# A change to a kernel

A Trainium2 kernel in Tile. Each change is traced through the code before it is run; then its result is given, and at the end why.

## The inputs

From the reference program:

~~~python
kernel_name = 'mk_xattn_ffn_d4_seqx_r4_9437e5'
~~~

The reference program's inputs, by name, type and shape:

~~~text
x: float32 [16, 256, 256]
ctx_1024: float32 [16, 256, 256]
mask_BxS2_ik0: int32 [16, 256]
L0_xattn_Wq: float32 [256, 256]
L0_xattn_Wk: float32 [256, 256]
L0_xattn_Wv: float32 [256, 256]
L0_ffn_Wg: float32 [8, 256]
L0_ffn_ln_scale: float32 [8, 256]
L0_ffn_ln_bias: float32 [8, 256]
L0_ffn_W1: float32 [8, 256, 64]
L0_ffn_b1: float32 [8, 64]
L0_ffn_W2: float32 [8, 64, 256]
L0_ffn_b2: float32 [8, 256]
L1_xattn_w_q: float32 [256, 256]
L1_xattn_w_kv: float32 [256, 512]
L1_xattn_w_proj: float32 [256, 256]
L1_xattn_b_proj: float32 [256]
L1_xattn_g_x: float32 [256]
L1_xattn_b_x: float32 [256]
L1_xattn_g_kv: float32 [256]
L1_xattn_b_kv: float32 [256]
L1_ffn_Wg: float32 [256, 16]
L1_ffn_W1: float32 [16, 256, 1024]
L1_ffn_A1: float32 [16, 256, 16]
L1_ffn_B1: float32 [16, 16, 1024]
L1_ffn_W2: float32 [16, 1024, 256]
L1_ffn_A2: float32 [16, 1024, 16]
L1_ffn_B2: float32 [16, 16, 256]
L2_xattn_Wq: float32 [256, 256]
L2_xattn_bq: float32 [256]
L2_xattn_Wk: float32 [256, 256]
L2_xattn_bk: float32 [256]
L2_xattn_Wv: float32 [256, 256]
L2_xattn_bv: float32 [256]
L2_xattn_Wo: float32 [256, 256]
L2_xattn_bo: float32 [256]
L2_ffn_ln1_w: float32 [256]
L2_ffn_c_attn_w: float32 [256, 768]
L2_ffn_c_proj_w: float32 [256, 256]
L2_ffn_ln2_w: float32 [256]
L2_ffn_router_w: float32 [256, 8]
L2_ffn_w1: float32 [256, 4096]
L2_ffn_w2: float32 [4096, 256]
L3_xattn_g1: float32 [256]
L3_xattn_b1: float32 [256]
L3_xattn_g2: float32 [256]
L3_xattn_b2: float32 [256]
L3_xattn_Wq: float32 [256, 512]
L3_xattn_Wkv: float32 [256, 1024]
L3_xattn_Wout: float32 [512, 256]
L3_xattn_bout: float32 [256]
L3_ffn_weight: float32 [256, 256]
L3_ffn_bias: float32 [256]
~~~

## The kernel

This version passes the check below. Parts that the changes do not touch are left out, as marked.

~~~python
from contextlib import ExitStack, contextmanager
import ml_dtypes
import numpy as np
import concourse.bass as bass
import concourse.tile as tile
from concourse import bass_isa, mybir
F32 = mybir.dt.float32
BF16 = mybir.dt.bfloat16
BF = ml_dtypes.bfloat16
I32 = mybir.dt.int32
U32 = mybir.dt.uint32
# ... lines 12 to 17 stand in the diff
S = 256
D = 256
NI = S // P
NC = D // P
# ... lines 22 to 24 left out
MASK_FILL = -1e9
# ... lines 26 to 28 left out
def bcast(ap, axis, n):
    ap = ap.unsqueeze(axis)
    shape = list(ap.shape)
    shape[axis] = n
    return ap.to_broadcast(shape)
FILL_ROW = 8
HN, HD = 8, 64
VC, QR = HD + 2, HD + 1
class Stack:
    def __init__(self, ctx, tc, aps):
        self.ctx, self.tc, self.nc, self.a = ctx, tc, tc.nc, aps
        pool = lambda name, bufs, **kw: ctx.enter_context(tc.tile_pool(name=name, bufs=bufs, **kw))
        self.keep = pool("keep", 1)
        self.aw = pool("aw", 1)
        self.small = pool("small", 2)
# ... lines 44 to 49 stand in the diff
    @contextmanager
    def psum(self, big, out, one):
        with ExitStack() as ctx:
            pool = lambda name, bufs: ctx.enter_context(
                self.tc.tile_pool(name=self.name(name), bufs=bufs, space=bass.MemoryType.PSUM)
            )
            self.ps_big, self.ps_o, self.ps_1 = pool("ps_big", big), pool("ps_o", out), pool("ps_1", one)
            yield
    def tile(self, pool, shape, tag, dtype=F32):
        return pool.tile(shape, dtype, tag=tag, name=self.name(tag))
# ... lines 60 to 81 stand in the diff
        for b in range(first, behind):
            t = self.tile(self.keep, [P, NI, D], f"x{b}")
            nc.sync.dma_start(t, self.a["x"][b].rearrange("(i p) d -> p i d", p=P))
            self.x.append(t)
    def context(self, pool, b):
        t = self.tile(pool, [P, NI, D], "ctx")
        self.nc.sync.dma_start(t, self.a["ctx_1024"][b].rearrange("(i p) d -> p i d", p=P))
        return t
    def column(self, pool, key, n):
# ... lines 91 to 93 left out
    def row(self, pool, key, n=D):
# ... lines 95 to 97 left out
    def row_all(self, pool, key, n=D):
# ... lines 99 to 105 left out
    def mean_var(self, pool, src, tag):
        nc = self.nc
        st = self.tile(pool, [P, NI, nc.vector.BN_STATS_DIM], tag + "st")
        mv = self.tile(pool, [P, NI, nc.vector.BN_AGGR_DIM], tag + "mv")
        for i in range(NI):
            nc.vector.bn_stats(st[:, i, :], src[:, i, :])
            nc.vector.bn_aggr(mv[:, i, :], st[:, i, :])
        return mv
    def rstd(self, pool, mv, tag, twice=False):
        nc = self.nc
        t = self.tile(pool, [P, NI], tag + "ve")
        r = self.tile(pool, [P, NI], tag + "r")
        if twice:
            nc.gpsimd.tensor_scalar(t, mv[:, :, 1], 1.0 + EPS, EPS * EPS, ALU.mult, ALU.add)
        else:
            nc.gpsimd.tensor_scalar(t, mv[:, :, 1], EPS, None, ALU.add)
        nc.gpsimd.tensor_tensor(r, t, self.mhalf, ALU.pow)
        return r
    def centred(self, pool, src, mv, r, tag):
        t = self.tile(pool, [P, NI, D], tag)
        for i in range(NI):
            self.nc.vector.tensor_scalar(
                t[:, i, :], src[:, i, :], mv[:, i, 0:1], r[:, i : i + 1], ALU.subtract, ALU.mult
            )
        return t
    def transposed(self, src, dst, scale=None, shift=None):
        nc = self.nc
        ps = self.tile(self.ps_1, [P, NC, S], "ps1")
        for c in range(NC):
            for i in range(NI):
                nc.tensor.transpose(
                    ps[:, c, i * P : (i + 1) * P], src[:, i, c * P : (c + 1) * P], self.ident
                )
        if scale is None:
            nc.scalar.copy(dst, ps)
            return
        for c in range(NC):
            nc.scalar.activation(
# ... lines 144 to 202 stand in the diff
                if we:
# ... lines 204 to 262 stand in the diff
        k = self.tile(three, [P, 2, S], "k")
        w["q"], w["k"] = (q, qo), k
        ps = self.channels(wq, xT)
        if q_add is not None:
            nc.vector.tensor_tensor(q, ps, bcast(q_add, 2, S), ALU.add)
            nc.vector.tensor_scalar(qo, q, self.odd, None, ALU.mult)
        elif relu:
            nc.vector.tensor_scalar(q, ps, 0.0, None, ALU.max)
            nc.vector.tensor_scalar(qo, ps, 0.0, self.odd, ALU.max, ALU.mult)
# ... lines 272 to 275 left out
        ps = self.channels(wk, cT)
# ... lines 277 to 286 left out
        ps = self.tile(self.ps_1, [P, NI, D], "ps1")
# ... lines 288 to 294 left out
        part = ps.rearrange("p i (h d) -> p i h d", h=16)
# ... lines 296 to 308 left out
        ps = self.tile(self.ps_1, [P, 2, S], "ps1")
# ... lines 310 to 315 left out
    def scores(self, we, wm, s, causal, masked, scale):
        nc = self.nc
        t, e, jj = s // 4, s // 2 % 2, s % 2
        rows = lambda j: slice(32 * j, 32 * j + (32 if e else 16))
# ... lines 320 to 324 left out
        for i in range(NI):
            at = slice(i * P, (i + 1) * P)
            for u in range(2):
# ... lines 328 to 342 left out
                if we:
                    j = 2 * jj + u
                    sel = self.sel[:, e, :] if not masked else we["fill"][:, e, at]
# ... lines 346 to 357 left out
        if we:
# ... lines 359 to 362 left out
            else:
                for i in range(NI):
# ... lines 365 to 368 left out
                    nc.gpsimd.affine_select(
                        out=diag, in_=diag, pattern=[[0, 2], [1, P]], base=0,
                        channel_multiplier=-1, compare_op=ALU.is_ge, fill=0.0,
                    )
        if wm:
            into = wm["max"][:, t, :, e, 2 * (1 - jj) : 2 * (1 - jj) + 2].rearrange("p i u -> p u i")
            if causal:
                for i in range(NI):
                    nc.vector.tensor_reduce(
                        into[:, :, i], pm[:, :, i, 0 : (i + 1) * P], AX.X, ALU.max, negate=True
                    )
# ... lines 380 to 401 stand in the diff
        nc = self.nc
        t, e = divmod(g, 2)
        if e == 0:
            w["po", t] = self.tile(self.ps_o, [P, 2, S], "pso")
        po = w["po", t]
        for i in range(NI):
            lo = i * P if causal else 0
# ... lines 409 to 418 left out
    def quotients(self, w, t):
        nc = self.nc
        if t == 0:
            w["o"] = self.tile(self.att1, [P, NI, D], "o")
        ps = self.tile(self.ps_1, [P, NI, 2, P], "ps1")
        for i in range(NI):
            for e in range(2):
                nc.tensor.transpose(ps[:, i, e, :], w["uT", t][:, e, i * P : (i + 1) * P], self.ident)
        ps = ps.rearrange("p i e (j r) -> p i (e j) r", r=32)
        inv = self.tile(self.small, [P, NI, 8], "inv")
# ... lines 429 to 468 stand in the diff
            )
        nc.gpsimd.tensor_scalar(keep, keep, -1.0, 1.0, ALU.mult, ALU.add)
        return keep, fill
    def weights16(self, name, out=True):
        keys = ("wq", "wk", "wv") + (("wo",) if out else ())
        return {k: self.matrix(self.aw, self.a[name + k], k, D) for k in keys}
    def attention64(self, **how):
        nc, tc = self.nc, self.tc
        with ExitStack() as ctx:
            one = ctx.enter_context(tc.tile_pool(name=self.name("a1"), bufs=1))
            self.att = ctx.enter_context(tc.tile_pool(name=self.name("a2"), bufs=2))
            ctx.enter_context(self.psum(2, 2, 2))
            self.ready.standing(one)
            standing = []
# ... lines 483 to 490 left out
            work = [{} for _ in range(B)]
            for _ in self.front(0, work[0], standing[0], **how):
                pass
            for b in range(B):
                steps = [self.back(b, work[b], standing[b % 2], **how)]
                if b + 1 < B:
                    ahead = self.front(b + 1, work[b + 1], standing[(b + 1) % 2], **how)
                    steps += [ahead, ahead]
                while steps:
                    steps = [g for g in steps if next(g, self) is not self]
    def front(self, b, work, standing, *, wq, wk, wv, scale, q_scale, q_shift, kv_scale, kv_shift, **_):
# ... lines 502 to 508 stand in the diff
        self.transposed(xn, xT, q_scale, q_shift)
        yield
        cmv = self.mean_var(two, cn, "c")
        cn = self.centred(two, cn, cmv, self.rstd(two, cmv, "c"), "xn")
        cT = self.tile(two, [P, NC, S], "cT")
        self.transposed(cn, cT, kv_scale, kv_shift)
        yield
        q_aug = self.tile(two, [QR, HN, S], "q")
# ... lines 517 to 519 left out
                ps = self.tile(self.ps_1, [P, 2, S], "ps1")
# ... lines 521 to 536 left out
            ps = self.tile(self.ps_1, [P, HN * HD], "ps1")
# ... lines 538 to 557 left out
            ps = self.tile(self.ps_1, [P, 2, S], "ps1")
# ... lines 559 to 565 left out
    def back(self, b, work, standing, *, wo, o_add, **_):
        nc, two, xs = self.nc, self.att, self.x[b]
# ... lines 568 to 580 left out
        def times_v(h, pT):
# ... lines 582 to 587 left out
            oT = self.tile(two, [VC, 2, S], "uT")
            nc.scalar.copy(oT, po[0:VC])
            ps = self.tile(self.ps_1, [P, NI, 2, VC], "ps1")
# ... lines 591 to 596 left out
        before = None
# ... lines 598 to 607 left out
        oT = self.tile(two, [P, nk, S], "oT")
        for c in range(0, nk, 2):
            ps = self.tile(self.ps_1, [P, 2, S], "ps1")
# ... lines 611 to 617 left out
        ps = self.tile(self.ps_1, [P, NI, D], "ps1")
# ... lines 619 to 626 left out
    def weights64(self, pool, name):
        load = lambda src, tag: self.matrix(pool, src, tag, D)
# ... lines 629 to 632 left out
    def norm_block(self, pool, xnT, k, twice=False, scale=None):
        for half in range(2):
            xs = self.x[2 * k + half]
            mv = self.mean_var(pool, xs, "x")
            xn = self.centred(pool, xs, mv, self.rstd(pool, mv, "x", twice), "xn")
            self.transposed(xn, xnT[:, :, half * S : (half + 1) * S], scale)
    def layer0(self):
# ... lines 640 to 648 stand in the diff
                for c in range(NC):
                    nc.sync.dma_start(w1[:, c], a["L0_w1"][:, c * P : (c + 1) * P, :].rearrange("e p h -> p e h"))
                ls, lb = self.tile(one, [P, NC, 8], "ls"), self.tile(one, [P, NC, 8], "lb")
                nc.sync.dma_start(ls, a["L0_ls"].rearrange("(c p) e -> p c e", p=P))
                nc.sync.dma_start(lb, a["L0_lb"].rearrange("(c p) e -> p c e", p=P))
                b1 = self.row(one, "L0_b1", 512)
                nc.sync.dma_start(r.w2[0:64], a["L0_w2"].rearrange("e h d -> h e d"))
                nc.sync.dma_start(r.w2[64:65], a["L0_b2"])
                for c in range(NC):
                    nc.vector.tensor_tensor(
                        r.w1.rearrange("p e c h -> p c e h")[:, c], w1[:, c], bcast(ls[:, c], 2, 64), ALU.mult
                    )
                ps = self.tile(self.ps_1, [1, 512], "ps1")
                for e in range(8):
                    for c in range(NC):
                        nc.tensor.matmul(
                            ps[:, e * 64 : (e + 1) * 64], lb[:, c, e : e + 1], w1[:, c, e, :],
                            start=c == 0, stop=c == NC - 1,
                        )
# ... lines 668 to 692 stand in the diff
                    a1, b1 = self.tile(lora, [16, D], "a1"), self.tile(lora, [16, 512], "b1")
                    nc.sync.dma_start(a1, a["L1_a1t"][e])
                    nc.sync.dma_start(b1, a["L1_b1"][e, :, at])
                    for c in range(NC):
                        ps = self.tile(self.ps_1, [P, 512], "ps1")
                        nc.tensor.matmul(ps, a1[:, c * P : (c + 1) * P], b1, start=True, stop=True)
                        into = r.w1[:, e, c, at]
                        nc.vector.tensor_tensor(into, ps, into, ALU.add)
                def second():
                    a2, b2 = self.tile(lora, [16, 512], "a2"), self.tile(lora, [16, D], "b2")
                    nc.sync.dma_start(a2, a["L1_a2t"][e, :, at])
                    nc.sync.dma_start(b2, a["L1_b2"][e])
                    for f in range(0, 4, 2):
                        ps = self.tile(self.ps_1, [P, 2, D], "ps1")
                        for u in range(2):
                            nc.tensor.matmul(ps[:, u, :], a2[:, (f + u) * P : (f + u + 1) * P], b2, start=True, stop=True)
                        into = r.w2[:, e, 4 * half + f : 4 * half + f + 2, :]
                        nc.vector.tensor_tensor(into, ps, into, ALU.add)
# ... lines 711 to 728 stand in the diff
                v_add=self.row_all(own, "L2_bv"), o_add=self.row_all(own, "L2_bo"), **w,
            )
    def layer2_ffn(self):
        nc, tc, a = self.nc, self.tc, self.a
        with ExitStack() as ctx:
            own = ctx.enter_context(tc.tile_pool(name="l2", bufs=1))
            w = self.weights16("L2f_")
            ln1 = self.column(own, "L2f_ln1", 2)
# ... lines 737 to 749 stand in the diff
            self.attention16(
                own=True, causal=True, scale=0.25, q_twice=True, q_scale=ln1, inner=True, after=after, **w
            )
            r.experts(AF.Gelu)
    def layer3_attention(self):
        with self.tc.tile_pool(name="l3w", bufs=2) as pool, self.tc.tile_pool(name="l3", bufs=1) as own:
            w = self.weights64(pool, "L3_")
            col = lambda key: self.column(own, key, 2)
            self.attention64(
                scale=0.125, q_scale=col("L3_g1"), q_shift=col("L3_b1"), kv_scale=col("L3_g2"),
                kv_shift=col("L3_b2"), o_add=self.row(own, "L3_bo"), **w,
# ... lines 761 to 784 left out
    def layer3_ffn(self, out):
        nc, tc = self.nc, self.tc
        with ExitStack() as ctx:
            one = ctx.enter_context(tc.tile_pool(name="q1", bufs=1))
            two = ctx.enter_context(tc.tile_pool(name="q2", bufs=2))
# ... lines 790 to 795 left out
            wq = self.tile(one, [P, NC, D], "wq8", BF16)
# ... lines 797 to 813 left out
            for n in range(NB):
                xq = self.tile(two, [P, NC, BLK], "xq8", BF16)
                self.fp8_rounded(two, xnTs[n], xs8, xq, BLK)
                for half in range(2):
                    b = 2 * n + half
                    ps = self.tile(self.ps_1, [P, NI, D], "ps1")
                    for i in range(NI):
                        at = half * S + i * P
                        for c in range(NC):
                            nc.tensor.matmul(
                                ps[:, i, :], xq[:, c, at : at + P], wq[:, c, :], start=c == 0, stop=c == NC - 1
                            )
                    o = self.tile(two, [P, NI, D], "o16", BF16)
                    nc.vector.scalar_tensor_tensor(o, ps, back, bcast(bias, 1, NI), ALU.mult, ALU.add)
# ... lines 828 to 833 stand in the diff
        self.layer0()
        self.layer1()
        self.layer2_attention()
# ... lines 837 to 839 left out
class Routed:
    rows = B * S
    region = rows + P
    most = 132
    def __init__(self, stack, pool, *, e, k, run, hidden, gate, tag, scale=None):
        self.s, self.nc = stack, stack.nc
        self.e, self.k, self.run, self.hidden, self.scale = e, k, run, hidden, scale
        s, nc = stack, self.nc
        self.by_choice = run == e
        self.slots = k if self.by_choice else run
        self.tiles = self.rows * k * run // e // P + (run - 1 if self.by_choice else 0)
        self.all_tiles = self.tiles if self.by_choice else self.rows * min(k, run) // P + run - 1
        tile = lambda shape, name, dtype=F32: s.tile(pool, shape, name, dtype)
        keep = lambda shape, name, dtype=F32: s.tile(s.keep, shape, name + tag, dtype)
        self.small = hidden == 64
        self.w1 = tile([P, run, NC, hidden], "rw1")
        self.nf = max(hidden // P, 1)
        if self.small:
            self.w2, self.bias = tile([hidden + 1, run, D], "rw2"), tile([1, run * hidden], "rbias")
# ... lines 859 to 870 stand in the diff
        load("c_ones_b", [P, P], BF16)
        load("c_jk", [P, 2])
# ... lines 873 to 879 stand in the diff
        self.gates = keep([P, n, self.slots], "gates")
        self.index = keep([P, n, self.slots], "index", I32)
        self.sent = s.sent
# ... lines 883 to 897 stand in the diff
        tt, ts, reduce = nc.vector.tensor_tensor, nc.vector.tensor_scalar, nc.vector.tensor_reduce
        xT = s.tile(s.att1, [P, NC, S], "rT")
        s.transposed(xn, xT, self.scale)
        yield
        lg = s.tile(s.ps_1, [P, NI, e], "ps1")
# ... lines 903 to 917 left out
        it, other = bcast(ex[:, :, 0:run], 3, e), bcast(ex, 2, run)
# ... lines 919 to 927 left out
        sel = self.chosen[:, here]
# ... lines 929 to 933 left out
        ps = s.tile(s.ps_1, [P, 3, run], "ps1")
# ... lines 935 to 943 left out
        to = tile([P, NI, slots], "rto", I32)
        if self.by_choice:
            t = tile([P, NI, k, e], "rt")
            tt(t, sel, bcast(place, 2, k), ALU.mult)
            reduce(pos, t, AX.X, ALU.add)
            nc.vector.tensor_copy(to, pos)
        else:
            off = tile([P, NI, run], "roff")
# ... lines 952 to 959 stand in the diff
                ).ins
                if self.scatters:
# ... lines 962 to 967 stand in the diff
                tt(t, sel, bcast(ex, 2, k), ALU.mult)
                reduce(g, t, AX.X, ALU.add)
                z = tile([P, NI], "rz")
                reduce(z, g, AX.X, ALU.add)
            else:
                tt(g, sel[:, :, :, 0], ex[:, :, 0:run], ALU.mult)
# ... lines 974 to 980 left out
    def ends(self, pool):
# ... lines 982 to 984 left out
        rows, whole = tile([P, run], "rows"), tile([P, run], "whole", I32)
# ... lines 986 to 995 left out
        step = tile([P, run], "step")
# ... lines 997 to 999 left out
    def table(self, pool, tag, done, shape, no, n, last, step):
# ... lines 1001 to 1003 left out
        expert, before, most = tile("expert"), tile("before"), tile("most")
# ... lines 1005 to 1016 left out
        first = tile("first")
# ... lines 1018 to 1034 left out
        nr, slots = self.rows // P, self.slots
# ... lines 1036 to 1047 left out
        at = tile(list(pos.shape), "at")
# ... lines 1049 to 1053 left out
    def experts(self, func):
        s, nc, tc, a = self.s, self.nc, self.s.tc, self.s.a
        run, hidden = self.run, self.hidden
        w1 = self.w1.rearrange("p e c f -> p (e c f)")
        w2 = self.w2.rearrange("p e d -> p (e d)") if self.small else self.w2.rearrange("p e f d -> p (e f d)")
# ... lines 1059 to 1062 left out
        far, most = (run - 1) * self.region + self.rows - P, (run - 1) * unit
        with ExitStack() as ctx:
# ... lines 1065 to 1104 left out
            def load(start):
                x = s.tile(eight, [P, D], "ex")
                go = nc.sync.dma_start(x, self.sent[bass.ds(start, P), :]).ins
                for put in self.scatters:
                    tc.add_manual_dep(go, put.name, DATA, reason="rows of any scatter")
                return x
            def turned(x):
                pt = s.tile(ps, [P, NC, P], "psx")
                for c in range(NC):
                    nc.tensor.transpose(pt[:, c, :], x[:, c * P : (c + 1) * P], s.ident)
                xT = s.tile(four, [P, NC, P], "exT")
                if self.scale is None:
                    nc.vector.tensor_copy(xT, pt)
                else:
                    nc.vector.tensor_tensor(xT, pt, bcast(self.scale, 2, P), ALU.mult)
                return xT
# ... lines 1121 to 1166 left out
            with tc.manual_schedule(engines={eng.PE}):
                ahead, many = 6, self.tiles
                x, xT, h = {}, {}, {}
# ... lines 1170 to 1189 left out
            with tc.If(more > many):
                left = self.all_tiles - many
# ... lines 1192 to 1195 left out
                first, expert = self.table(one, "r", done, [1, left], no, n, last, step)
# ... lines 1197 to 1199 left out
                with tc.For_i(0, left, 1) as t:
                    start = nc.values_load(late[:, 0, bass.ds(t, 1)], engines=[eng.SP], max_val=far, **limits)
                    place = nc.values_load(late[:, 1, bass.ds(t, 1)], engines=[eng.PE], max_val=most, **limits)
                    hT = hiddens_turned(0, hiddens(place, turned(load(start))))
                    result(bass.ds((t + many) * P, P), place, hT)
            s.ready = self
    def standing(self, pool):
        self.turns = []
# ... lines 1208 to 1234 stand in the diff
def split(w):
    w = w.reshape(*w.shape[:-1], 2, 2, 4, 16)
    return np.swapaxes(w, -3, -2).reshape(*w.shape[:-4], 256)
def columns(v):
    return np.ascontiguousarray(v.reshape(-1, P).T)
def laid_out(i):
    i = {k: np.asarray(v) for k, v in i.items()}
    a = {k: i[k] for k in ("x", "ctx_1024", "mask_BxS2_ik0")}
# ... lines 1243 to 1250 left out
    fill, col = 4.0 * MASK_FILL, np.zeros(P, np.float32)
    for n in range(3):
        part = float(np.float32(fill).astype(BF))
# ... lines 1254 to 1256 left out
    above = np.arange(P)[None, :] > np.arange(P)[:, None]
# ... lines 1258 to 1311 left out
~~~

## The check

Each version is built for the chip and then run in the instruction-level simulator with its race detector on. The run must end, and the outputs must be finite and agree with the reference within bounds. A version can fail by a data race, a semaphore race, a deadlock, NaN or inf, wrong values, a read of memory that it has not written, or a refusal by the build. The simulator fills memory that was never written with NaN and refuses most reads of bytes that still belong to an earlier tile. Tile gives a tile its slot at its first write; tiles of one tag take their slots in the order in which the code first writes them, while other ready work may be reordered; a deadlock over slots is found when the kernel is built.

## Change 1, to the kernel above

~~~diff
--- before.py
+++ after.py
@@ -12,6 +12,7 @@
 AF = mybir.ActivationFunctionType
 ALU = mybir.AluOpType
 AX = mybir.AxisListType
+ALL = {getattr(mybir.EngineType, e) for e in ("PE", "Activation", "DVE", "Pool", "SP")}
 DATA = mybir.DependencyInfo(mybir.DependencyClass.Sync, mybir.DependencyReason.DATA)
 P = 128
 B = 16
@@ -44,6 +45,7 @@
         self.uid = 0
         self.dram = pool("dram", 1, space=bass.MemoryType.DRAM)
         self.x, self.ready, self.chores = [], None, []
+        self.fetches, self.puts = [], []
     def name(self, what):
         self.uid += 1
         return f"{what}_{self.uid}"
@@ -60,22 +62,34 @@
     def constants(self):
         nc = self.nc
         self.ident = self.tile(self.keep, [P, P], "ident")
-        nc.sync.dma_start(self.ident, self.a["c_ident"])
+        nc.scalar.dma_start(self.ident, self.a["c_ident"])
         self.ones = self.tile(self.keep, [1, P], "ones")
         nc.vector.memset(self.ones, 1.0)
         self.mhalf = self.tile(self.keep, [P, NI], "mhalf")
         nc.gpsimd.memset(self.mhalf, -0.5)
-        load = lambda key, shape, dtype=F32: self.loaded(key, shape, dtype)
-        self.ident_b = load("c_ident_b", [P, P], BF16)
-        self.sel = load("c_sel_max", [P, 2, P], BF16)
-        self.causal = load("c_causal", [P, P], BF16)
-        self.fill_ones = load("c_fill_ones", [P, P], BF16)
-        self.odd = load("c_odd", [P, 1])
-        self.fill_col = load("c_fill_col", [P, 1])
-        self.sel_col = load("c_sel_col", [P, 2])
+        self.ident_b = self.loaded("c_ident_b", [P, P], BF16)
+        self.sel = self.loaded("c_sel_max", [P, 2, P], BF16)
+        self.causal = self.loaded("c_causal", [P, P], BF16)
+        self.fill_ones = self.loaded("c_fill_ones", [P, P], BF16)
+        self.odd = self.loaded("c_odd", [P, 1])
+        self.fill_col = self.loaded("c_fill_col", [P, 1])
+        self.sel_col = self.loaded("c_sel_col", [P, 2])
+        self.vs = []
+        for n in range(3):
+            v = self.tile(self.keep, [P, NI, 16, 32], f"v{n}")
+            nc.gpsimd.memset(v, 1.0)
+            self.vs.append(v)
+        self.negs = []
+        for n in range(2):
+            m = self.tile(self.keep, [P, NI, P], f"neg{n}", BF16)
+            nc.vector.memset(m, 0.0)
+            r = m.rearrange("p i (j r) -> p i j r", r=32)
+            nc.vector.memset(r[:, :, :, FILL_ROW : FILL_ROW + 3], 1.0)
+            self.negs.append(m)
+        self.spot = self.tile(self.keep, [1, 1], "spot")
     def loaded(self, key, shape, dtype=F32):
         t = self.tile(self.keep, shape, key, dtype)
-        self.nc.sync.dma_start(t, self.a[key])
+        self.nc.scalar.dma_start(t, self.a[key])
         return t
     def load_rows(self, first, behind):
         nc = self.nc
@@ -144,59 +158,57 @@
                 dst[:, c, :], ps[:, c, :], AF.Identity,
                 bias=0.0 if shift is None else shift[:, c : c + 1], scale=scale[:, c : c + 1],
             )
-    def attention16(self, *, after=None, inner=False, **how):
+    def attention16(self, *, after=None, **how):
         nc, tc = self.nc, self.tc
         with ExitStack() as ctx:
-            one = ctx.enter_context(tc.tile_pool(name=self.name("a1"), bufs=1))
-            self.att1 = one
-            self.att = ctx.enter_context(tc.tile_pool(name=self.name("a2"), bufs=2))
-            self.att3 = ctx.enter_context(tc.tile_pool(name=self.name("a3"), bufs=3))
-            self.pTs = ctx.enter_context(tc.tile_pool(name=self.name("a4"), bufs=4))
+            pool = lambda name, bufs: ctx.enter_context(
+                tc.tile_pool(name=self.name(name), bufs=bufs, reuse_waits="tile")
+            )
+            self.att1, self.att, self.att3 = pool("a1", 1), pool("a2", 2), pool("a3", 3)
+            self.pTs, self.att6 = pool("a4", 4), pool("a6", 6)
             ctx.enter_context(self.psum(2, 1, 3))
-            self.vs = []
-            for n in range(3):
-                v = self.tile(one, [P, NI, 16, 32], f"v{n}")
-                nc.gpsimd.memset(v, 1.0)
-                self.vs.append(v)
-            self.negs = []
-            for n in range(2):
-                m = self.tile(one, [P, NI, P], f"neg{n}", BF16)
-                nc.gpsimd.memset(m, 0.0)
-                if how.get("masked"):
-                    r = m.rearrange("p i (j r) -> p i j r", r=32)
-                    nc.gpsimd.memset(r[:, :, :, FILL_ROW : FILL_ROW + 3], 1.0)
-                self.negs.append(m)
-            if self.ready:
-                self.ready.standing(one)
-            with tc.manual_schedule(engines={mybir.EngineType.PE}):
+            own = how.get("own", False)
+            with tc.manual_schedule(engines=ALL):
                 work = [{"b": b} for b in range(B)]
                 at = lambda b: work[b] if 0 <= b < B else None
-                if not how.get("own"):
-                    work[0]["ctx"] = self.context(self.att, 0)
-                for it in range(-2, B + (2 if after else 1)):
-                    w = at(it + 3)
-                    if w and not how.get("own"):
-                        w["ctx"] = self.context(self.att, it + 3)
-                    for _ in range(min(3, len(self.chores))):
-                        self.chores.pop(0)()
-                    self.iteration(at(it - 2), at(it - 1), at(it), at(it + 1), at(it + 2), inner, after, how)
+                if not own:
+                    for b in range(2):
+                        work[b]["ctx"] = self.context(self.att, b)
+                if self.ready:
+                    self.ready.standing(self.att1)
+                for it in range(-3, B + (2 if after else 1)):
+                    if self.ready and 0 <= it + 4 < B:
+                        self.fetches += self.ready.fetched(it + 4)
+                    self.iteration(
+                        at(it - 2), at(it - 1), at(it), at(it + 1), at(it + 2), at(it + 3), at(it + 4), after, how
+                    )
+                while self.puts:
+                    self.puts.pop(0)()
         self.ready = None
-    def iteration(self, wr, wo_, we, wm, wf, inner, after, how):
-        f = self.project(wf, inner, **how) if wf else iter(())
-        r = wr["after"] if wr and after else iter(())
-        step = lambda g: next(g, None)
-        causal = how.get("causal", False)
-        step(f)
+    def iteration(self, wr, wo_, we, wm, wf, wn, wl, after, how):
+        none = iter(())
+        f = self.project(wf, **how) if wf else none
+        n = self.norm(wn, **how) if wn else none
+        r = wr["after"] if wr and after else none
+        causal, masked = how.get("causal", False), how.get("masked", False)
+        def step(*gs):
+            for g in gs:
+                next(g, None)
         for s in range(8):
-            self.scores(we, wm, s, causal, how.get("masked", False), how["scale"])
+            self.scores(we, wm, s, causal, masked, how["scale"])
             if s == 0:
                 if wo_:
                     self.times_v(wo_, 3, causal)
                 step(f)
                 step(r)
+                if we:
+                    self.negated(we, 1)
+                step(n)
+                if wl and not how.get("own") and wl["b"] > 1:
+                    wl["ctx"] = self.context(self.att, wl["b"])
             elif s == 1:
                 if we:
-                    self.negated(we, 1)
+                    self.negated_turned(we, 1)
                 step(f)
                 step(r)
             elif s == 2:
@@ -204,59 +216,88 @@
                     self.times_v(we, 0, causal)
                 if wo_:
                     self.quotients(wo_, 1)
+                step(r)
+                step(n)
             elif s == 3:
                 step(f)
-                step(r)
+                step(n)
             elif s == 4:
                 if we:
                     self.times_v(we, 1, causal)
                 if wo_:
-                    self.turned(wo_, after, **how)
+                    self.turned(wo_, **how)
+                step(r)
+                if wm:
+                    self.negated(wm, 0)
+                step(n)
             elif s == 5:
                 if wm:
-                    self.negated(wm, 0)
+                    self.negated_turned(wm, 0)
                 step(f)
                 step(r)
             elif s == 6:
                 if we:
                     self.times_v(we, 2, causal)
                     self.quotients(we, 0)
+                if wo_ and how.get("inner"):
+                    wo_["inner"] = self.centred(self.att, self.x[wo_["b"]], wo_["mv"], wo_["r"], "inner")
+                step(n)
             else:
                 if wo_:
                     self.projected(wo_, after, **how)
-                step(f)
-    def project(self, w, inner, *, wq, wk, wv, own=False, relu=False, q_twice=False, q_scale=None,
-                q_shift=None, kv_scale=None, kv_shift=None, kv_norm=False, q_add=None, k_add=None,
-                v_add=None, masked=False, o_add=None, **_):
+                step(n)
+                for _ in range(min(3, len(self.chores))):
+                    self.chores.pop(0)()
+            if wm or wr:
+                for jobs in [self.fetches or self.puts] + ([self.puts] if self.fetches and s in (1, 3) else []):
+                    if jobs:
+                        jobs.pop(0)()
+        for go in self.fetches:
+            go()
+        self.fetches = []
+    def norm(self, w, *, own=False, inner=False, q_twice=False, kv_norm=False, masked=False, o_add=None, **_):
+        nc, two = self.nc, self.att
+        b = w["b"]
+        xs = self.x[b]
+        if masked:
+            w["raw"] = self.tile(self.att1, [P, S], "raw", I32)
+            nc.sync.dma_start(w["raw"], self.a["mask_BxS2_ik0"][b].partition_broadcast(P))
+        results = self.ready.combine(b) if self.ready else iter(())
+        for _ in range(3):
+            for _ in range(3):
+                next(results, None)
+            yield
+        mv = self.mean_var(self.att6, xs, "x")
+        r = self.rstd(two, mv, "x", q_twice)
+        if inner:
+            w["mv"], w["r"] = mv, self.rstd(self.att6, mv, "y")
+        yield
+        w["xn"] = self.centred(two, xs, mv, r, "xn")
+        if o_add is not None:
+            nc.gpsimd.tensor_tensor(xs, xs, bcast(o_add, 1, NI), ALU.add)
+        cn = w.get("ctx")
+        if kv_norm:
+            cmv = self.mean_var(two, cn, "c")
+            r = self.rstd(two, cmv, "c")
+        yield
+        if kv_norm:
+            for i in range(NI):
+                nc.vector.tensor_scalar(
+                    cn[:, i, :], cn[:, i, :], cmv[:, i, 0:1], r[:, i : i + 1], ALU.subtract, ALU.mult
+                )
+        yield
+    def project(self, w, *, wq, wk, wv, own=False, relu=False, q_scale=None, q_shift=None, kv_scale=None,
+                kv_shift=None, q_add=None, k_add=None, v_add=None, masked=False, **_):
         nc, two, three = self.nc, self.att, self.att3
         b = w["b"]
-        xs = self.x[b]
-        if self.ready:
-            self.ready.combine(b)
-        mv = self.mean_var(two, xs, "x")
-        xn = self.centred(two, xs, mv, self.rstd(two, mv, "x", q_twice), "xn")
-        if inner:
-            w["inner"] = self.centred(three, xs, mv, self.rstd(two, mv, "y"), "inner")
-        if not own:
-            cn = w["ctx"]
-            if kv_norm:
-                cmv = self.mean_var(two, cn, "c")
-                r = self.rstd(two, cmv, "c")
-                for i in range(NI):
-                    nc.vector.tensor_scalar(
-                        cn[:, i, :], cn[:, i, :], cmv[:, i, 0:1], r[:, i : i + 1], ALU.subtract, ALU.mult
-                    )
-        if o_add is not None:
-            nc.gpsimd.tensor_tensor(xs, xs, bcast(o_add, 1, NI), ALU.add)
         if masked:
-            keep, w["fill"] = self.key_mask(two, three, b)
-        yield
+            keep, w["fill"] = self.key_mask(w["raw"])
         xT = self.tile(self.att1, [P, NC, S], "xT")
-        self.transposed(xn, xT, q_scale, q_shift)
+        self.transposed(w["xn"], xT, q_scale, q_shift)
         cT = xT
         if not own:
             cT = self.tile(self.att1, [P, NC, S], "cT")
-            self.transposed(cn, cT, kv_scale, kv_shift)
+            self.transposed(w["ctx"], cT, kv_scale, kv_shift)
         yield
         q = self.tile(three, [P, 2, S], "q")
         qo = self.tile(three, [P, 2, S], "qo")
@@ -380,22 +421,23 @@
             else:
                 nc.vector.tensor_reduce(into, pm, AX.X, ALU.max, negate=True)
     def negated(self, w, t):
-        nc, two, three = self.nc, self.att, self.att3
+        nc = self.nc
         m = w["max"][:, t].rearrange("p i e j -> p i j e")
-        neg = self.negs[t]
-        rows = neg.rearrange("p i (j r) -> p i j r", r=32)
+        rows = self.negs[t].rearrange("p i (j r) -> p i j r", r=32)
         left = m
         for n in range(3):
             into = rows[:, :, :, n : n + 6 : 3]
             nc.vector.tensor_copy(into, left)
             if n < 2:
-                r = self.tile(two, [P, NI, 4, 2], "left")
+                r = self.tile(self.att, [P, NI, 4, 2], "left")
                 nc.vector.tensor_tensor(r, left, into, ALU.subtract)
                 left = r
+    def negated_turned(self, w, t):
+        nc = self.nc
         ps = self.tile(self.ps_1, [P, S], "ps1", BF16)
         for i in range(NI):
-            nc.tensor.transpose(ps[:, i * P : (i + 1) * P], neg[:, i, :], self.ident_b)
-        negT = self.tile(three, [P, S], f"negT{t}", BF16)
+            nc.tensor.transpose(ps[:, i * P : (i + 1) * P], self.negs[t][:, i, :], self.ident_b)
+        negT = self.tile(self.att3, [P, S], f"negT{t}", BF16)
         nc.scalar.copy(negT, ps)
         w.setdefault("negT", {})[t] = negT
     def times_v(self, w, g, causal):
@@ -429,40 +471,34 @@
         nc.vector.reciprocal(inv, ps[:, :, :, 16])
         o = w["o"].rearrange("p i (h d) -> p i h d", d=16)
         nc.vector.tensor_tensor(o[:, :, 8 * t : 8 * t + 8, :], ps[:, :, :, 0:16], bcast(inv, 3, 16), ALU.mult)
-    def turned(self, w, after, *, wo=None, **_):
-        nc = self.nc
+    def turned(self, w, *, wo=None, **_):
         if wo is None:
-            nc.gpsimd.tensor_tensor(self.x[w["b"]], self.x[w["b"]], w["o"], ALU.add)
-            if after is not None:
-                w["after"] = after(w["b"], self.x[w["b"]])
-                next(w["after"])
+            self.nc.vector.tensor_tensor(self.x[w["b"]], self.x[w["b"]], w["o"], ALU.add)
             return
         oT = self.tile(self.att1, [P, NC, S], "oT")
         self.transposed(w["o"], oT)
         w["oT"] = oT
     def projected(self, w, after, *, wo=None, **_):
         nc = self.nc
-        if wo is None:
-            return
-        ps = self.tile(self.ps_1, [P, NI, D], "ps1")
-        for i in range(NI):
-            for c in range(NC):
-                nc.tensor.matmul(
-                    ps[:, i, :], w["oT"][:, c, i * P : (i + 1) * P], wo[:, c, :], start=c == 0, stop=c == NC - 1
-                )
         rows = w.get("inner", self.x[w["b"]])
-        nc.vector.tensor_tensor(rows, ps, rows, ALU.add)
+        if wo is not None:
+            ps = self.tile(self.ps_1, [P, NI, D], "ps1")
+            for i in range(NI):
+                for c in range(NC):
+                    nc.tensor.matmul(
+                        ps[:, i, :], w["oT"][:, c, i * P : (i + 1) * P], wo[:, c, :],
+                        start=c == 0, stop=c == NC - 1,
+                    )
+            nc.vector.tensor_tensor(rows, ps, rows, ALU.add)
         if after is not None:
             w["after"] = after(w["b"], rows)
             next(w["after"])
-    def key_mask(self, two, three, b):
+    def key_mask(self, raw):
         nc = self.nc
-        raw = self.tile(self.att1, [P, S], "raw", I32)
-        nc.sync.dma_start(raw, self.a["mask_BxS2_ik0"][b].partition_broadcast(P))
         keep = self.tile(self.att1, [P, S], "keep")
         nc.gpsimd.tensor_copy(keep, raw)
         nc.gpsimd.tensor_scalar(keep, keep, 0.0, None, ALU.is_equal)
-        fill = self.tile(three, [P, 2, S], "fill", BF16)
+        fill = self.tile(self.att3, [P, 2, S], "fill", BF16)
         for e in range(2):
             nc.gpsimd.tensor_scalar(
                 fill[:, e, :], keep, self.fill_col, self.sel_col[:, e : e + 1], ALU.mult, ALU.add
@@ -502,7 +538,11 @@
         nc, two, xs = self.nc, self.att, self.x[b]
         v_aug, neg_max, k_aug = standing
         cn = self.context(two, b)
-        self.ready.combine(b)
+        if b + 1 < B:
+            for go in self.ready.fetched(b + 1):
+                go()
+        for _ in self.ready.combine(b):
+            pass
         mv = self.mean_var(two, xs, "x")
         xn = self.centred(two, xs, mv, self.rstd(two, mv, "x", True), "xn")
         xT = self.tile(two, [P, NC, S], "xT")
@@ -640,9 +680,7 @@
         nc, tc, a = self.nc, self.tc, self.a
         with ExitStack() as ctx:
             own = ctx.enter_context(tc.tile_pool(name="l0", bufs=1))
-            self.load_rows(0, 1)
             w = self.weights16("L0_", out=False)
-            self.load_rows(1, B)
             r = Routed(self, own, e=8, k=1, run=8, hidden=64, gate="L0_wg", tag="L0")
             def weights(one):
                 w1 = self.tile(one, [P, NC, 8, 64], "w1")
@@ -668,25 +706,31 @@
                 nc.vector.tensor_tensor(r.bias, ps, b1, ALU.add)
             def after(b, rows):
                 mv = self.mean_var(self.att, rows, "i")
-                xn = self.centred(self.att, rows, mv, self.rstd(self.att, mv, "i", True), "rn")
+                rs = self.rstd(self.att, mv, "i", True)
+                yield
+                xn = self.centred(self.att, rows, mv, rs, "rn")
                 yield
                 yield from r.route(self.att, b, xn)
             with tc.tile_pool(name="l0w", bufs=1) as one:
-                r.clear(one)
-                self.chores.append(lambda: weights(one))
+                load = lambda first: lambda: self.load_rows(first, min(first + 3, B))
+                self.chores += [load(n) for n in range(1, B, 3)]
+                self.chores += [r.constants, lambda: weights(one), *r.clear(one)]
                 self.attention16(relu=True, scale=0.25, after=after, **w)
+            self.next_weights = self.weights16("L1_")
             r.experts(AF.Gelu)
     def layer1(self):
         nc, tc, a = self.nc, self.tc, self.a
         with ExitStack() as ctx:
             own = ctx.enter_context(tc.tile_pool(name="l1", bufs=1))
             lora = ctx.enter_context(tc.tile_pool(name="lora", bufs=1))
-            w = self.weights16("L1_")
+            w = self.next_weights
             col = lambda key: self.column(own, key, 2)
             r = Routed(self, own, e=16, k=4, run=4, hidden=1024, gate="L1_wg", tag="L1")
-            for e in range(4):
-                nc.sync.dma_start(r.w1[:, e], a["L1_w1"][e].rearrange("(c p) f -> p c f", p=P))
-                nc.sync.dma_start(r.w2[:, e], a["L1_w2"][e].rearrange("(f p) d -> p f d", p=P))
+            def load(e):
+                def go():
+                    nc.sync.dma_start(r.w1[:, e], a["L1_w1"][e].rearrange("(c p) f -> p c f", p=P))
+                    nc.sync.dma_start(r.w2[:, e], a["L1_w2"][e].rearrange("(f p) d -> p f d", p=P))
+                return go
             def low_rank(e, half):
                 at = slice(half * 512, half * 512 + 512)
                 def first():
@@ -711,18 +755,22 @@
                 return first, second
             def after(b, rows):
                 mv = self.mean_var(self.att, rows, "i")
-                xn = self.centred(self.att, rows, mv, self.rstd(self.att, mv, "i"), "rn")
+                rs = self.rstd(self.att, mv, "i")
+                yield
+                xn = self.centred(self.att, rows, mv, rs, "rn")
                 yield
                 yield from r.route(self.att, b, xn)
-            self.chores = [go for e in range(4) for half in range(2) for go in low_rank(e, half)]
+            self.chores += [r.constants, *(load(e) for e in range(4))]
+            self.chores += [go for e in range(4) for half in range(2) for go in low_rank(e, half)]
             self.attention16(
                 scale=0.25, q_twice=True, q_scale=col("L1_gx"), q_shift=col("L1_bx"), kv_norm=True,
                 kv_scale=col("L1_gkv"), kv_shift=col("L1_bkv"), masked=True,
                 o_add=self.row_all(own, "L1_bo"), after=after, **w,
             )
+            self.next_weights = self.weights16("L2_")
             r.experts(AF.Gelu_apprx_tanh)
     def layer2_attention(self):
-        w = self.weights16("L2_")
+        w = self.next_weights
         with self.tc.tile_pool(name="l2a", bufs=1) as own:
             self.attention16(
                 scale=0.25, q_add=self.column(own, "L2_bq", 2), k_add=self.column(own, "L2_bk", 2),
@@ -737,13 +785,18 @@
             r = Routed(
                 self, own, e=8, k=2, run=8, hidden=512, gate="L2f_wg", tag="L2", scale=self.column(own, "L2f_ln2", 2)
             )
-            for e in range(8):
-                at = slice(e * 512, e * 512 + 512)
-                nc.sync.dma_start(r.w1[:, e], a["L2f_w1"][:, at].rearrange("(c p) f -> p c f", p=P))
-                nc.sync.dma_start(r.w2[:, e], a["L2f_w2"][at, :].rearrange("(f p) d -> p f d", p=P))
+            def load(e):
+                def go():
+                    at = slice(e * 512, e * 512 + 512)
+                    nc.sync.dma_start(r.w1[:, e], a["L2f_w1"][:, at].rearrange("(c p) f -> p c f", p=P))
+                    nc.sync.dma_start(r.w2[:, e], a["L2f_w2"][at, :].rearrange("(f p) d -> p f d", p=P))
+                return go
+            self.chores += [r.constants, *(load(e) for e in range(8))]
             def after(b, rows):
                 mv = self.mean_var(self.att, rows, "i")
-                xn = self.centred(self.att, rows, mv, self.rstd(self.att, mv, "i"), "rn")
+                rs = self.rstd(self.att, mv, "i")
+                yield
+                xn = self.centred(self.att, rows, mv, rs, "rn")
                 nc.gpsimd.tensor_tensor(self.x[b], self.x[b], rows, ALU.add)
                 yield
                 yield from r.route(self.att, b, xn)
@@ -828,6 +881,7 @@
                     nc.vector.tensor_tensor(self.x[b], self.x[b], o, ALU.add)
                     nc.sync.dma_start(out[b].rearrange("(i p) d -> p i d", p=P), self.x[b])
     def run(self, out):
+        self.load_rows(0, 1)
         self.constants()
         self.sent = self.tile(self.dram, [8 * Routed.region, D], "sent")
         self.results = self.tile(self.dram, [Routed.most * P, D], "results")
@@ -859,12 +913,11 @@
         else:
             self.w2 = tile([P, run, self.nf, D], "rw2")
         self.wg = tile([P, NC, e], "rwg")
-        nc.sync.dma_start(self.wg, s.a[gate].rearrange("(c p) e -> p c e", p=P))
-        self.c = {}
+        self.c, self.todo = {}, [(self.wg, s.a[gate].rearrange("(c p) e -> p c e", p=P))]
         def load(key, shape, dtype=F32, part=None):
             t = self.c[key] = tile(shape, key, dtype)
             src = s.a[f"{key}_{tag}"] if f"{key}_{tag}" in s.a else s.a[key]
-            nc.sync.dma_start(t, src if part is None else src[:, 0:part])
+            self.todo.append((t, src if part is None else src[:, 0:part]))
         load("c_below", [P, run, e])
         load("c_upto", [P, run, run])
         load("c_before", [P, P], BF16)
@@ -873,7 +926,6 @@
         load("c_p", [P, 1])
         load("c_base", [P, run], part=run)
         self.next = tile([P, run], "next")
-        nc.vector.tensor_copy(self.next, self.c["c_base"])
         n = self.rows // P
         self.pos = tile([P, n, self.slots], "pos")
         self.chosen = tile([P, n, self.slots, run if self.by_choice else 1], "chosen")
@@ -883,15 +935,20 @@
         self.results = s.results[0 : self.all_tiles * P, :]
         self.group, self.scatters = "scatters" + tag, []
         self.bound = run * self.region - 1
+    def constants(self):
+        for t, src in self.todo:
+            self.nc.sync.dma_start(t, src)
+        self.nc.vector.tensor_copy(self.next, self.c["c_base"])
     def clear(self, pool):
         z = self.s.tile(pool, [P, 4, D], "zeros")
-        self.nc.gpsimd.memset(z, 0.0)
-        for e in range(8):
-            self.nc.sync.dma_start(self.sent[e * self.region : e * self.region + P, :], z[:, 0, :])
         into = self.s.results.rearrange("(p r) d -> p r d", p=P)
+        def first():
+            self.nc.gpsimd.memset(z, 0.0)
+            for e in range(8):
+                self.nc.sync.dma_start(self.sent[e * self.region : e * self.region + P, :], z[:, 0, :])
         def some(r):
             return lambda: self.nc.sync.dma_start(into[:, r : r + 4, :], z)
-        self.s.chores += [some(r) for r in range(0, self.most, 4)]
+        return [first, *(some(r) for r in range(0, self.most, 4))]
     def route(self, pool, b, xn):
         s, nc, e, k, run, slots, c = self.s, self.nc, self.e, self.k, self.run, self.slots, self.c
         tile = lambda shape, tag, dtype=F32: s.tile(pool, shape, tag, dtype)
@@ -952,8 +1009,9 @@
             ts(off, sel[:, :, :, 0], -FAR, FAR, ALU.mult, ALU.add)
             tt(pos, place, off, ALU.add)
             nc.vector.tensor_copy(to, pos)
-        for i in range(NI):
-            for j in range(slots):
+        def put(i, j):
+            def go():
+                nc.gpsimd.memset(s.spot, 0.0)
                 go = nc.gpsimd.indirect_dma_start(
                     out=self.sent, out_offset=bass.IndirectOffsetOnAxis(ap=to[:, i, j : j + 1], axis=0),
                     in_=xn[:, i, :], in_offset=None, bounds_check=self.bound, oob_is_err=False,
@@ -962,6 +1020,9 @@
                     s.tc.declare_no_dep(go, group=self.group, reason="each row has a place of its own")
                 s.tc.add_to_no_dep_group(self.group, go)
                 self.scatters.append(go)
+            return go
+        s.puts += [put(i, j) for i in range(NI) for j in range(slots)]
+        yield
         if k > 1:
             if self.by_choice:
                 t = tile([P, NI, k, e], "rt")
@@ -1208,27 +1269,26 @@
         for u in range(2):
             y = self.s.tile(pool, [P, NI, self.slots, D], f"fetched{u}")
             if not self.by_choice:
-                self.nc.gpsimd.memset(y, 0.0)
+                self.nc.vector.memset(y, 0.0)
             self.turns.append(y)
-        self.fetch(0)
-    def fetch(self, b):
-        for i in range(NI):
-            for j in range(self.slots):
-                self.nc.gpsimd.indirect_dma_start(
-                    out=self.turns[b % 2][:, i, j, :], out_offset=None, in_=self.results,
-                    in_offset=bass.IndirectOffsetOnAxis(ap=self.index[:, NI * b + i, j : j + 1], axis=0),
-                    bounds_check=self.all_tiles * P - 1, oob_is_err=False,
-                )
+        for go in self.fetched(0):
+            go()
+    def fetched(self, b):
+        def fetch(i, j):
+            return lambda: self.nc.gpsimd.indirect_dma_start(
+                out=self.turns[b % 2][:, i, j, :], out_offset=None, in_=self.results,
+                in_offset=bass.IndirectOffsetOnAxis(ap=self.index[:, NI * b + i, j : j + 1], axis=0),
+                bounds_check=self.all_tiles * P - 1, oob_is_err=False,
+            )
+        return [fetch(i, j) for i in range(NI) for j in range(self.slots)]
     def combine(self, b):
         nc, y, xs = self.nc, self.turns[b % 2], self.s.x[b]
-        if b + 1 < B:
-            self.fetch(b + 1)
         if self.k == 1:
-            nc.vector.tensor_tensor(xs, y[:, :, 0, :], xs, ALU.add)
+            yield nc.vector.tensor_tensor(xs, y[:, :, 0, :], xs, ALU.add)
             return
         for i in range(NI):
             for j in range(self.slots):
-                nc.vector.scalar_tensor_tensor(
+                yield nc.vector.scalar_tensor_tensor(
                     xs[:, i, :], y[:, i, j, :], self.gates[:, NI * b + i, j : j + 1], xs[:, i, :],
                     ALU.mult, ALU.add,
                 )
~~~

### Trace

1. Diff, hunk by hunk.
 - `ALL` names five engines; `fetches` and `puts` are new job lists.
 - Constants move to scalar-queue DMAs; `vs`, `negs` and `spot` go into `keep`.
 - `attention16` orders all engines by hand, adds pool `att6` (6 buffers) and starts at `it=-3`.
 - `iteration` has new step places and pops one fetch or put per `s`.
 - `norm` is split from `project`; `key_mask` takes `raw`; `negated` is split in two; `turned` no longer takes `after`, and `projected` alone starts it.
 - Layer 0, 1 and 2 weights, constants and x rows become chores; `after` gains a yield.
 - `Routed.constants`, `clear` and `fetched` are lists or closures, `combine` a generator; scatters become `put` closures, with a yield after they are queued.

2. x rows. `load_rows(0, 1)` runs first. Chores start at 1, 4, 7, 10, 13. At `it=-3`, `s=7`, three pops load x1 to x9; at `it=-2`, x10 to x15, then `r.constants`. `norm` at `it=-2` reads x[1], which exists by then. Layer 0 has 5+1+1+1+33 = 41 chores against 21 iterations of three, so all run before `experts`.

3. `norm` has six segments: three of results, statistics, centring, context scaling. The calls stand at `s` = 0, 2, 3, 4, 6, 7, six in all. The results loops allow nine pulls; `combine` yields at most 2·4 = 8. All additions precede `mean_var` at `s=4`.

4. Is `ctx` (2 buffers) overwritten early? At `s=0` the order is `step(f)`, which transposes context it+2, and only then `wl["ctx"] = self.context(...)` for it+4, which takes that slot. `raw` has the same order: `key_mask` runs in `step(f)`, the new DMA in `step(n)`. Both close.

5. `att6`: the statistics of b are written at iteration b-3 and read for `inner` at b+1, `s=6`. By then those of b+4 are written: five live, six buffers.

6. `negs` now has ones at the fill rows in unmasked layers too. They meet `self.sel` there, whose values at those rows are not printed; the masked tile uses `sel_col` plus a fill term, which suggests zeros there. `vs` is set to 1.0 once and stays in `keep`. The space total cannot be formed from the printed lines.

7. Fetches. At iteration `it`, `fetched(it+4)` writes `turns[(it+4)%2]`, last read by `combine(it+2)` one iteration before. Leftovers are issued by `for go in self.fetches`. `combine` of that row runs in the next iteration, after they are issued. This closes.

8. Do puts drain as fast as they arrive? In layer 1, `run=4` with `e=16`, so `slots=4` and each row block queues 2·4 = 8 puts. The ready object is layer 0's, with `k=1` by choice: 2 fetches per iteration. The pop line is `[self.fetches or self.puts] + ([self.puts] if self.fetches and s in (1, 3) else [])`.
 - `s=0`: a fetch.
 - `s=1`: a fetch and a put.
 - `s=2` to `s=7`: one put each. At `s=3` fetches are empty, so there is no second put.
 Seven puts leave per iteration and eight arrive, while `it+4 < 16`.

9. Which `s` queues them? `step(r)` stands at `s` = 0, 1, 2, 4, 5: centring at 0, transposing at 1, then the rest of `route`. Lines 903 to 943 are left out, so the yields there are unseen. Five calls match centring, transposing, two routing segments and the gates after the new yield; this places the queueing at `s=4`. With no hidden yield it would be `s=2`; with two, `s=5`.

10. By hand for `s=4`.
 - `it=2`: 8 arrive, pops at 4, 5, 6, 7, 4 remain.
 - `it=3`: three pops, 8 arrive, four pops, 5 remain.
 - The remainder grows by one: 8 after `it=6`, 9 after `it=7`, 12 after `it=10`.
 At the start of `it=11` there are 4 puts of b=7 and 8 of b=8.

11. What do the late puts hold? Each reads `in_=xn[:, i, :]`, the `rn` tile, in `self.att` with 2 buffers. At `it=11`, `s=0`, `after` of b=9 writes a third `rn` and needs the slot of b=7. The puts of b=7 are written in the code at `s` = 1, 2, 3 and 4. Is that only a delay? At `it=8` one put of b=4 remains, at `s=1`. No printed Pool work before it needs a later Vector result, so Pool can reach it and Vector resumes. The same holds for puts at `s=2` and `s=3`.

12. The put at `s=4` of `it=11` is different. Before it, `step(n)` at `s=4` runs `rstd` for b=14: `nc.gpsimd.tensor_scalar(t, mv[:, :, 1], ...)` needs `mv` from Vector's `bn_aggr`. All engines keep written order, and on Vector that `bn_aggr` stands behind the centring of `rn` for b=9. Vector waits for the put of b=7, the put stands behind `rstd` on Pool, and `rstd` waits for Vector. That is a closed cycle. Queueing at `s=5` brings it one iteration sooner. At `s=2` only 2 old puts remain at `it=11` and 3 at `it=12` (no fetch then, so `s` = 0, 1, 2), which escapes.

13. Remaining places. `spot` is only written, by Pool. Clearing of `sent` is written at `it=-1`, before any put at `it>=2`. `next_weights` uses tags in `aw` after attention's last use of them; it can wait for release. Layers 0 and 2 queue 2 and 4 puts with no fetches, so no backlog forms.

14. Forecast: the seven-against-eight drain is certain, and with the likely placement of the hidden yields it becomes a slot cycle among Vector and Pool in layer 1, expected to be found at build. Unseen yields leave some chance of a pass.

Verdict before the run: it deadlocks (chance of passing: 24 in 100).

### Result

The version deadlocked.

~~~text
DeadlockException: Deadlock detected!
Tile wo_3124_13903 (needed by I-13904, InstDMACopy from kernel.py::118) is waiting for a slot of tag 'wo' of pool 'aw' (bufs=1); all of that tag's slots are held by wo_1271_5534.
Tile wq_3121_13897 (needed by I-13898, InstDMACopy from kernel.py::118) is waiting for a slot of tag 'wq' of pool 'aw' (bufs=1); all of that tag's slots are held by wq_1268_5528.
Tile wk_3122_13899 (needed by I-13900, InstDMACopy from kernel.py::118) is waiting for a slot of tag 'wk' of pool 'aw' (bufs=1); all of that tag's slots are held by wk_1269_5530.
Tile wv_3123_13901 (needed by I-13902, InstDMACopy from kernel.py::118) is waiting for a slot of tag 'wv' of pool 'aw' (bufs=1); all of that tag's slots are held by wv_1270_5532.
Tile rn_2721_11796 (needed by I-11797, InstTensorScalarPtr from kernel.py::141) is waiting for a slot of tag 'rn' of pool 'a2_1640' (bufs=2); all of that tag's slots are held by rn_2545_10928, rn_2633_11362.
Tile raw_2812_12240 (needed by I-12241, InstDMACopy from kernel.py::264) is waiting for a slot of tag 'raw' of pool 'a1_1639' (bufs=1); all of that tag's slots are held by raw_2724_11806.
If the tiles on a line above must be live at the same time, raise bufs= for their tag or give some of them another tag.
  line 1368, in kernel: with tile.TileContext(nc) as tc, ExitStack() as ctx:
~~~

## Trying a fix

Steps 8, 10 and 12 found this. rn_2721_11796 waits while rn_2545_10928 and rn_2633_11362 hold both slots; raw_2812_12240 and the four aw weights queue behind. The pop line's `(1, 3)` yields seven puts, never a second at `s=3`; eight must leave. `s=0` still has a fetch.

~~~diff
--- before.py
+++ after.py
@@ -250,5 +250,5 @@
                     self.chores.pop(0)()
             if wm or wr:
-                for jobs in [self.fetches or self.puts] + ([self.puts] if self.fetches and s in (1, 3) else []):
+                for jobs in [self.fetches or self.puts] + ([self.puts] if self.fetches and s in (0, 1) else []):
                     if jobs:
                         jobs.pop(0)()
~~~

In layer 1 the two fetches at `s=0` and `s=1` now each bring a put, so eight leave for eight queued. Queued at `s=4`, four go at once and four by `s=3` of the next iteration, before the third `rn` at the iteration after. The new put at `s=0` adds no early wait on Vector. The deadlock may have hidden a later order cycle, a race or a space overflow, which keeps the chance well below certain. Chance of passing: 77 in 100.

The patched version passed the check.

The run confirms that one more put per layer 1 iteration cures the deadlock and that no second fault fails this check; the patched version was not run on a chip. Still unproven are the queueing at `s=4`, which the forecast assumed from left-out lines, and the engine pair. Nothing is undone; the patch gives up only the lone fetch at `s=0`. Eight out against eight in leaves no surplus.

## Why change 1 failed

Tile frees a slot only after every access to the tile that holds it. With all engines kept in written order, a tile's last read must therefore be issued before anything on its own engine that waits, directly or through other engines, on the write needing its slot. A drain slower than its arrivals pushes the reads later with each iteration; more buffers for the tag only put off the point at which that order breaks, and a loop that ends soon enough may never reach it. Before the change, `route` issued the scatters itself, so they stood ahead of later `rn` writes, and only PE was ordered by hand.

On a chip. The build stops while the instructions are being ordered, so no program exists and nothing reaches a chip.

The trace in hindsight. Steps 8, 10, 11 and 12 decided it, and they hold. Step 9 rested on left-out lines for the place of the queueing; the result fits `s=4` or `s=5` and speaks against `s=2`, which step 12 found to escape. The exact iteration and the Vector and Pool pair remain likely only, since the message names neither. The patched version's pass settles the doubts of steps 6 and 13 for this check: neither the spare rows of `negs`, nor the space total, nor the `aw` release fails it.

To carry over. When direct issues become a job list drained at fixed places, count jobs in and out per iteration in every layer, and check, on engines kept in written order, that a job's last read of a rotating tile is issued before anything on its engine that waits, directly or through other engines, on the write that needs the slot.
